# Modulated projection with shared and routed two-layer feed-forward experts

A Trainium2 kernel in Tile, and a series of changes to it. Each change is traced through the code, then its result is given.

The kernel projects the tokens with modulated weights in `z_unit`, runs a shared two-layer feed-forward block over them in `NU` units, and then runs routed units on token rows gathered per expert. Matrix products are built as seven block products, one level deep in `layer1_once` and two levels deep in `layer1_twice` and `layer2_twice`, with TensorE accumulating in PSUM and VectorE and ScalarE forming sums and activations. While the shared units run, hooks placed between their products prepare the experts' weights: `split_hooks` writes sums into `w1E`, `w2E`, `s2S` and `s2E`, and the DMAs listed in `copies` fill further DRAM blocks. Tiles of one tag share a fixed number of slots, and accesses to tiles, DRAM tiles included, are tracked, so a read waits for the writes that the code placed before it. A hook runs only if its key is one that the running unit looks up, in layer two through `at`.

## The inputs

The reference program's inputs, by name, type and shape:

~~~text
x: float32 [2, 2048, 512]
cond_1024: float32 [2, 512]
L0_cond_weight: float32 [512, 512]
L0_ffn_gate_w: float32 [2, 512]
L0_ffn_w1: float32 [2, 512, 2048]
L0_ffn_b1: float32 [2, 2048]
L0_ffn_w2: float32 [2, 2048, 512]
L0_ffn_b2: float32 [2, 512]
L0_ffn_sw1: float32 [512, 2048]
L0_ffn_sb1: float32 [2048]
L0_ffn_sw2: float32 [2048, 512]
L0_ffn_sb2: float32 [512]
~~~

## The kernel

This version passes the check below. Parts that the changes do not touch are left out, as marked.

~~~python
import math
from contextlib import ExitStack
import concourse.bass as bass
import concourse.tile as tile
from concourse import mybir
from concourse.bass import ts
from concourse._compat import with_exitstack
F32 = mybir.dt.float32
I32 = mybir.dt.int32
AF = mybir.ActivationFunctionType
ALU = mybir.AluOpType
@with_exitstack
def kernel_body(
    ctx: ExitStack,
    tc: tile.TileContext,
    xT: bass.AP,
    x: bass.AP,
    condT: bass.AP,
    cw: bass.AP,
    gate: bass.AP,
    w1: bass.AP,
    w2: bass.AP,
# ... lines 23 to 27 left out
):
    nc = tc.nc
    P = 128
    D, N = xT.shape
    B = condT.shape[2]
    E = gate.shape[0]
    H = sw1.shape[1]
    assert E == 2
    KD = D // P
    K2 = KD // 2
    T = 512
    NT = N // T
    TPB = NT // B
    NB = N // P
    HC = H // P
    H2 = HC // 2
    GC = 4
    NG = H // (GC * P)
    U = 2 * T
    NU = N // U
    NLARGE = NU - 1
    MID = NLARGE * U
    MID2 = MID + T
    SMALL = MID2 + 2 * P
    NSMALL = 3
    L = SMALL + NSMALL * P
    NS = L // P
    SCALE = 1.0 / math.sqrt(D)
    EPS = 1e-8
    TIE = 2.0 ** -25
# ... lines 58 to 60 left out
    const = ctx.enter_context(tc.tile_pool(name="const", bufs=1))
    wpool = ctx.enter_context(tc.tile_pool(name="wpool", bufs=3))
    work = ctx.enter_context(tc.tile_pool(name="work", bufs=1))
    dram = ctx.enter_context(tc.tile_pool(name="dram", bufs=1, space=bass.MemoryType.DRAM))
    psum = ctx.enter_context(tc.tile_pool(name="psum", bufs=4, space=bass.MemoryType.PSUM))
    def bank(tag, name):
        return psum.tile([P, T], F32, tag=tag, name=name)
    def io(name, shape=None):
        return work.tile(shape or [P, D], F32, tag="io", name=name, bufs=4)
    zs_all = work.tile([P, 7, K2, T], F32, tag="zs", name="zs_all")
    B11, T1, T2, T4, B21, B22, B12 = range(7)
    def zslot(i, W=T):
        return zs_all[:, i].rearrange("p k w -> p (k w)")[:, : K2 * W].rearrange("p (k w) -> p k w", k=K2)
    zD = dram.tile([N + P, D], F32, name="zD")
    zTD = [dram.tile([P, KD, U], F32, name=f"zTD{u}") for u in range(NU)]
    accD = dram.tile([N + P, D], F32, name="accD")
    s1W = dram.tile([H2, P, 14, P], F32, name="s1W")
    H4 = H2 // 2
    s2S = dram.tile([1, H4, P, 4, 2, D // 2], F32, name="s2S")
    s2E = dram.tile([E, H4, P, 4, 2, D // 2], F32, name="s2E")
    LV = ("A11", "A12", "A22", "S1", "S2", "S3", "S4")
    PARTS = ("a11", "S1", "S2", "S3", "S4", "a12", "a22")
    w1E = dram.tile([E, H4, P, 7, 7, P], F32, name="w1E")
    w2S = dram.tile([1, H4, P, 7, 4, P], F32, name="w2S")
    w2E = dram.tile([E, H4, P, 7, 4, P], F32, name="w2E")
    zeroR = dram.tile([E, D], F32, name="zeroR")
    cond_sb = const.tile([P, KD, B], F32, name="cond_sb")
    nc.sync.dma_start(cond_sb, condT)
    cw_sb = wpool.tile([P, KD, D], F32, tag="w2", name="cw_sb")
# ... lines 90 to 92 left out
    def load_xT(u, queue=nc.sync):
        xt[u] = work.tile([P, KD, U], F32, tag=f"h{u % 2}", name=f"xt{u}")
        for t in range(2):
            queue.dma_start(xt[u][:, :, ts(t, T)], xT_v[:, :, u * U + t * T : u * U + (t + 1) * T])
    ones = const.tile([P, P], F32, name="ones")
    nc.vector.memset(ones, 1.0)
    xt[0] = work.tile([P, KD, U], F32, tag="h0", name="xt0")
# ... lines 100 to 108 left out
    b1_sb = const.tile([P, E + 1, HC], F32, name="b1_sb")
    b2_sb = const.tile([P, KD, E + 1], F32, name="b2_sb")
    gate_sb = wpool.tile([P, E, D], F32, tag="w1a", name="gate_sb")
# ... lines 112 to 119 left out
    ident = const.tile([P, P], F32, name="ident")
# ... lines 121 to 125 left out
    before = const.tile([P, P], F32, name="before")
# ... lines 127 to 131 left out
    tok_i = const.tile([P, NB], I32, name="tok_i")
    nc.gpsimd.iota(tok_i, pattern=[[P, NB]], base=0, channel_multiplier=1)
    tok_f = const.tile([P, NB], F32, name="tok_f")
    nc.vector.tensor_copy(tok_f, tok_i)
    col_i = const.tile([P, P], I32, name="col_i")
    nc.gpsimd.iota(col_i, pattern=[[1, P]], base=0, channel_multiplier=0)
    col_f = const.tile([P, P], F32, name="col_f")
    nc.vector.tensor_copy(col_f, col_i)
    tokD = dram.tile([P * NS, 1], I32, name="tokD")
    idx = const.tile([P, NS], I32, name="idx")
    nc.gpsimd.iota(idx, pattern=[[0, NS]], base=N, channel_multiplier=1)
    def sums(o, a11, a12, a21, a22):
        s1, s2, s3, s4 = o
        nc.vector.tensor_add(s1, a21, a22)
        nc.vector.tensor_sub(s2, s1, a11)
        nc.vector.tensor_sub(s3, a11, a21)
        nc.vector.tensor_sub(s4, a12, s2)
# ... lines 149 to 154 left out
    ys = const.tile([P, KD, B], F32, name="ys")
    nc.vector.tensor_scalar_mul(ys, cond_sb, SCALE)
    ys2 = const.tile([P, KD, B], F32, name="ys2")
    nc.vector.tensor_mul(ys2, ys, ys)
    cws = work.tile([P, B, KD, D], F32, tag="O", name="cws")
    def modulate(b, parts=(slice(0, D),)):
        for part in parts:
            for k in range(KD):
                nc.vector.tensor_scalar_mul(cws[:, b, k, part], cw_sb[:, k, part], ys[:, k, b : b + 1])
    def halves(w):
        return [w[:, j * K2 : (j + 1) * K2, i * K2 * P : (i + 1) * K2 * P] for i in range(2) for j in range(2)]
    def sums0(b, tile):
        sums([tile[:, i] for i in range(4)], *halves(cws[:, b]))
        return tile
    modulate(0, (slice(0, half),))
    cwS = {0: wpool.tile([P, 4, K2, K2 * P], F32, tag="w2", name="cwS0")}
    cw2 = wpool.tile([P, KD, D], F32, tag="w2", name="cw2")
    dd = const.tile([P, KD, B], F32, name="dd")
    bsum = const.tile([P, KD], F32, name="bsum")
    def modulation_parts():
        for k in range(KD):
            nc.scalar.activation(cw2[:, k, :], cw_sb[:, k, :], AF.Square)
        var = const.tile([P, KD, B], F32, name="var")
# ... lines 178 to 180 left out
        vr = work.tile([P, D], F32, tag="zrow", name="vr", bufs=2)
# ... lines 182 to 187 left out
        root = const.tile([P, KD, B], F32, name="root")
        nc.scalar.activation(root, var, AF.Sqrt)
        d0 = const.tile([P, KD, B], F32, name="d0")
        nc.vector.reciprocal(d0, root)
        nt = const.tile([P, KD, B], F32, name="nt")
# ... lines 193 to 200 left out
    gdiff = work.tile([P, D], F32, tag="zrow", name="gdiff", bufs=2)
    def split_twice(todo):
        steps, held = [], {}
        def job(i, load, q, keep_sums, keep, keep_parts, then):
            def group(x, y):
                sums([y[:, : x(0, 0).shape[1], n] for n in range(4)],
                     x(0, 0), x(1, 0), x(0, 1), x(1, 1))
            def take():
                if i not in held:
                    held[i] = wpool.tile([P, 4, D], F32, tag="w2", name="jobr")
                    load(held[i])
                return held[i]
            def first():
                r = take()
                for f in loads[i + 1 : i + 3]:
                    f()
                S = held["S"] = [
                    work.tile([P, 2, 2, D // 2], F32, tag="cs", name=f"jobs{l}", bufs=2) for l in range(2)
                ]
                a, b = slice(0, D // 2), slice(D // 2, D)
                sums([S[l // 2][:, l % 2] for l in range(4)],
                     r[:, 0:2, a], r[:, 2:4, a], r[:, 0:2, b], r[:, 2:4, b])
                for l in range(2):
                    keep_sums(2 * l, S[l])
                    keep_parts(3 + 2 * l, 2, lambda k, m: S[l][:, :, k, m * P : D // 2])
            def of_sums(l):
                S = held["S"][l]
                if l == 0:
                    y = work.tile([P, 2, 4, P], F32, tag="zp", name="y0")
                else:
                    y = work.tile([P, 2, 4, P], F32, tag="cr", name="y1", bufs=2)
                group(lambda k, m: S[:, :, k, ts(m, P)], y)
                keep(3 + 2 * l, 2, y)
            def of_blocks(l0):
                r = held[i]
                if l0 == 0:
                    y = work.tile([P, 2, 4, P], F32, tag="cr", name="yb", bufs=2)
                else:
                    y = work.tile([P, 1, 4, P], F32, tag="zrow", name="yc", bufs=2)
                rj = r.rearrange("p (j k) d -> p j k d", k=2)
                if l0 == 0:
                    part = lambda k, m, to=D // 2: rj[:, :, k, m * P : to]
                    n = 2
                else:
                    part = lambda k, m, to=D: rj[:, 1:2, k, D // 2 + m * P : to]
                    n = 1
                group(lambda k, m: part(k, m, (l0 // 2) * (D // 2) + (m + 1) * P), y)
                keep(l0, n, y)
            loads.append(take)
            steps.append((4, first))
            steps.append((2.5, lambda: of_blocks(0)))
            steps.append((1.5, lambda: of_blocks(2)))
            if then:
                steps.append((4, lambda: then(q, held[i])))
            steps.append((2.5, lambda: of_sums(0)))
            steps.append((2.5, lambda: of_sums(1)))
        loads = []
        for i, j in enumerate(todo):
            job(i, *j)
        return loads[0], steps
    def job_w1(e, q):
        def load(r):
            for c in range(KD):
                nc.sync.dma_start(
                    r[:, c].rearrange("p (g h) -> p g h", h=P),
                    w1[e][ts(c, P), :].rearrange("p (g q h) -> q p g h", g=4, q=H4)[q],
                )
        def keep(l0, n, y):
            nc.sync.dma_start(w1E[e, q, :, l0 : l0 + n, 1:5], y)
        def keep_parts(l0, n, x):
            to = w1E[e, q, :, l0 : l0 + n]
            nc.sync.dma_start(to[:, :, 0], x(0, 0)[:, :, :P])
            nc.sync.dma_start(to[:, :, 5:7].rearrange("p l m h -> p l (m h)"), x(1, 0))
        return load, q, lambda l, S: None, keep, keep_parts, None
    def job_w2(src, q, dst, store, then):
        def load(r):
            nc.sync.dma_start(r, src.rearrange("(j k q p) d -> q p (j k) d", p=P, q=H4, k=2)[q])
        def keep_sums(l, S):
            nc.sync.dma_start(store[q, :, l : l + 2], S)
        def keep(l0, n, y):
            nc.sync.dma_start(dst[q, :, l0 : l0 + n], y)
        return load, q, keep_sums, keep, lambda l0, n, x: None, then
    part = {}
    rb1 = const.tile([P, E, HC], F32, name="rb1")
    zero_late = []
    def zeros_add(e, q, r):
        if q == 0:
            part[e] = work.tile([P, D], F32, tag="zrow", name=f"part{e}", bufs=2)
        for i in range(4):
            s = rb1[:, e, i * H4 + q : i * H4 + q + 1]
            if q == 0 and i == 0:
                nc.vector.tensor_scalar_mul(part[e], r[:, i, :], s)
            else:
                nc.vector.scalar_tensor_tensor(part[e], r[:, i, :], s, part[e], ALU.mult, add)
        if q == H4 - 1:
            zero_late.append(lambda: zeros_end(e))
    def zeros_end(e):
        pc = bank("pa", f"pcr{e}")
        nc.tensor.matmul(pc[:1, :D], ones[:, :1], part[e], start=True, stop=True)
        row = io(f"crow{e}")
        nc.vector.tensor_copy(row[:1, :], pc[:1, :D])
        nc.gpsimd.dma_start(zeroR[1 - e].unsqueeze(0), row[:1, :])
    split_jobs = [job_w2(sw2, q, w2S[0], s2S[0], None) for q in range(H4)]
    for e in range(E):
        for q in range(H4):
            split_jobs += [
                job_w1(e, q), job_w2(w2[e], q, w2E[e], s2E[e], lambda q, r, e=e: zeros_add(e, q, r))
            ]
    def split_hooks(n, wait):
        begin_first, steps = split_twice([split_jobs.pop(0) for _ in range(n)])
        total = sum(c for c, _ in steps)
        slots = 2 * (H2 - 1) - 2
        state = [0, 0.0]
        def step():
            for f in zero_late[:]:
                zero_late.remove(f)
                f()
            if state[0] == 0:
                begin_first()
            upto = total * max(0, state[0] - wait) / (slots - wait)
            state[0] += 1
            while steps and state[1] + steps[0][0] / 2 <= upto:
                cost, f = steps.pop(0)
                state[1] += cost
                f()
        hooks = {c: [step] for c in range(H2 - 1)}
        hooks.update({("in", c): [step] for c in range(H2 - 1)})
        return hooks
    score = const.tile([P, NB], F32, name="score")
    mask = const.tile([P, NB], F32, name="mask")
    zt = {}
    def rows_of(u, j, tag="pa"):
# ... lines 333 to 337 left out
        junk = work.tile([P, D], F32, tag="zp", name=f"junk{u}_{j}")
# ... lines 339 to 341 left out
        )
        nc.gpsimd.dma_start(zD[ts(c, P), :], zr)
    def z_sums(W=T, now=True):
        z = [zslot(i, W) for i in range(7)]
        steps = [
            lambda o=o, i=i, j=j: nc.vector.tensor_sub(z[o], z[i], z[j])
            for o, i, j in ((T1, B12, B11), (T2, B22, T1), (B12, B22, B12), (T4, B21, T2))
        ]
        if now:
            for f in steps:
                f()
        return steps
    def quarter_sums(t, x):
        Q = x.shape[2] // 2
# ... lines 356 to 360 left out
    def load_z(u, which=slice(0, 4)):
        for slot, k, t in ((B11, 0, 0), (B21, K2, 0), (B22, K2, T), (B12, 0, T))[which]:
            nc.gpsimd.dma_start(zslot(slot), zTD[u][:, k : k + K2, t : t + T])
    lo, hi, t0, t1 = slice(0, K2), slice(K2, KD), slice(0, T), slice(T, U)
    def z_unit(u):
        b = u * U // (N // B)
        x_ = xt[u]
        z_ = zt[u] = work.tile([P, KD, U], F32, tag=f"h{2 + u % 2}", name=f"zt{u}")
        rows = list(range(U // P)) if u > 0 else []
        a11, a12, a21, a22 = halves(cws[:, b])
        s1, s2, s3, s4 = (cwS[b][:, i] for i in range(4))
        x11, x12, x21, x22 = x_[:, lo, t0], x_[:, lo, t1], x_[:, hi, t0], x_[:, hi, t1]
        x1, x2, x4 = (
            work.tile([P, K2, T], F32, tag=tag, name=f"x{i}_{u}", bufs=2)
# ... lines 375 to 389 left out
        def temps(tag):
            return [work.tile([P, T], F32, tag=tag, name=f"z{tag}{u}_{i}", bufs=2) for i in range(K2)]
        def scaled(o, i, k):
            nc.scalar.mul(o, i, dd[:, k, b : b + 1])
        c1, u2, u3 = temps("s1"), temps("u2"), temps("u3")
        p1 = product("po", 1, a11, x11)
        for i in range(K2):
# ... lines 397 to 400 left out
        if u == 0:
            modulate(0, (slice(half, D),))
            nc.vector.tensor_add(s1, a21, a22)
            sub_(x1, x12, x11)
            sub_(s2, s1, a11)
            sub_(s3, a11, a21)
            sub_(x2, x22, x1)
# ... lines 408 to 416 left out
        def rest1():
            for i in range(K2):
                scaled(z_[:, i, t0], p1[i], i)
        def rest5(p5):
            for i in range(K2):
                nc.vector.tensor_add(z_[:, K2 + i, t1], p5[i], u3[i])
                scaled(z_[:, K2 + i, t1], z_[:, K2 + i, t1], K2 + i)
        if u == 0:
            p5 = product("po", 5, s1, x1)
            next(modulation)
        p6 = product("pa", 6, s2, x2)
# ... lines 428 to 440 left out
        if u > 0:
            p5 = product("po", 5, s1, x1)
        rest5(p5)
        if u == 0:
# ... lines 445 to 447 left out
        if u == 1:
            cwS[1] = sums0(1, wpool.tile([P, 4, K2, K2 * P], F32, tag="w2", name="cwS1"))
        p4 = product("pa", 4, a22, x4)
        for i in range(K2):
            nc.vector.tensor_add(z_[:, K2 + i, t0], p4[i], u3[i])
            scaled(z_[:, K2 + i, t0], z_[:, K2 + i, t0], K2 + i)
        nc.gpsimd.dma_start(zTD[u][:, :, t0], z_[:, :, t0])
        product("po", 3, s4, x22, p5)
        for i in range(K2):
            nc.vector.tensor_add(z_[:, i, t1], p5[i], u2[i])
            scaled(z_[:, i, t1], z_[:, i, t1], i)
        nc.gpsimd.dma_start(zTD[u][:, :, t1], z_[:, :, t1])
        for j in rows:
            rows_of(u - 1, j)
    def shared_a1(c):
        return sw1[:, ts(c, P)].rearrange("(k p) h -> p k h", p=P)
    def pair_tiles(name):
        return (
            wpool.tile([P, 8, P], F32, tag="w1a", name=f"wa{name}"),
            wpool.tile([P, 6, P], F32, tag="w1b", name=f"wb{name}"),
        )
# ... lines 469 to 474 left out
    def made_of(a1, keep=None):
        def made(c):
            wa, wb = pair_tiles(f"m_{c}")
            a21 = work.tile([P, K2, P], F32, tag="hs", name=f"a21_{c}", bufs=2)
# ... lines 479 to 519 left out
    def small(name, shape=None, dtype=F32):
        return const.tile(shape or [P, 1], dtype, name=name)
    def sort_parts():
# ... lines 523 to 564 left out
        NPC = NLARGE + 2 + NSMALL
# ... lines 566 to 574 left out
        def step(acc, r, at, by, name):
            jump = small(name, [P, NB])
            nc.vector.tensor_scalar(jump, r, at, by, ALU.is_ge, ALU.mult)
            nc.vector.tensor_add(acc, acc, jump)
        def line(name, of, by, plus):
            v = small(name)
            nc.vector.tensor_scalar(v, of, by, plus, ALU.mult, add)
            return v
# ... lines 583 to 634 left out
    def begin_late(n):
        for i in range(min(n, len(late))):
            if not isinstance(late[i], list):
                late[i] = [late[i]()]
# ... lines 639 to 643 left out
    def unit(name, W, src, bias, row, hooks, after):
        V = 2 * W
        def half_bank(tag, name):
            return bank(tag, name)[:, :W]
        weights, a2, d2, first_ws, split, split1 = src
        h11, h22, h12 = (
            work.tile([P, H2, W], F32, tag=f"h{i}", name=f"h{i}{name}") for i in (0, 1, 3)
        )
        h21 = None
        def end_before(part):
# ... lines 654 to 658 left out
            h21 = work.tile([P, H2, W], F32, tag="h2", name=f"h2{name}")
        Q = W // 2
        def quarter(x):
            return x.rearrange("p k w -> p (k w)").rearrange("p (c q) -> p c q", q=Q)
# ... lines 663 to 678 left out
        def layer1_once():
            ws = list(first_ws) + [weights(c) for c in range(len(first_ws), 2)]
            class Pair:
                def __init__(self, c):
                    self.c, self.w = c, ws[c][0]
                    self.s1, self.u2, self.u3 = (
                        work.tile([P, W], F32, tag=tag, name=f"{tag}{name}_{c}", bufs=2)
# ... lines 686 to 694 left out
                def relu(self, o, i, half):
                    hc = self.c + half * H2
                    nc.scalar.activation(o, i, AF.Relu, bias=bias[:, hc : hc + 1], scale=1.0)
                def p1(self):
                    self.product(self.b1, "A11", B11, True)
                    nc.scalar.copy(self.s1, self.b1)
                def p1_again(self):
                    nc.scalar.copy(self.b1, self.s1)
                def p2(self):
                    self.product(self.b1, "A12", B21)
                    self.relu(h11[:, self.c, :], self.b1, 0)
                def p5(self):
                    self.b5 = half_bank("po", f"p5{name}_{self.c}")
                    self.product(self.b5, "S1", T1, True)
                def p6(self):
                    self.product(self.b1, "S2", T2)
                    nc.scalar.copy(self.u2, self.b1)
                def p7(self):
                    self.product(self.b1, "S3", B12)
                    nc.scalar.copy(self.u3, self.b1)
                def c22(self):
                    nc.vector.tensor_add(h22[:, self.c, :], self.b5, self.u3)
                def p4(self):
                    self.product(self.b1, "A22", T4)
                    self.relu(h21[:, self.c, :], self.b1, 1)
                def end(self):
                    self.relu(h12[:, self.c, :], h12[:, self.c, :], 0)
                    self.relu(h22[:, self.c, :], h22[:, self.c, :], 1)
                def p3(self):
                    self.product(self.b5, "S4", B22)
                    nc.vector.tensor_add(h12[:, self.c, :], self.b5, self.u2)
# ... lines 726 to 781 left out
        def layer1_twice():
# ... lines 783 to 800 left out
            def halves_of(t):
                return t.rearrange("p (c q) -> p c q", c=2)
            class Operand1:
                def __init__(self, j, t=None):
                    x = zslot(plan(j)[1], W)
                    b11, b12, b21, b22 = x[:, 0, :Q], x[:, 0, Q:], x[:, 1, :Q], x[:, 1, Q:]
                    if t is None:
                        t = work.tile([P, 4, Q], F32, tag="cr", name=f"t{name}_{j}", bufs=2)
# ... lines 809 to 813 left out
            class Step:
                def __init__(self, n, x):
# ... lines 816 to 820 left out
                    self.s1, self.u2, self.u3 = (
                        work.tile([P, W], F32, tag=tag, name=f"{tag}{name}_{n}", bufs=2)
# ... lines 823 to 839 left out
                def p1(self):
                    self.product(self.b1, "a11", True)
                    nc.scalar.copy(self.s1, self.b1)
# ... lines 843 to 848 left out
                def p5(self):
                    self.b5 = bank("po", f"S1{name}_{self.n}")
                    self.product(self.b5, "S1", True)
                def p6(self):
                    self.product(self.b1, "S2")
                    nc.scalar.copy(self.u2, self.b1)
# ... lines 855 to 858 left out
                def p4(self):
                    self.product(self.b1, "a22")
                    if self.base:
                        tag = "cs" if self.n < len(steps) - 1 else "zrow"
                        t = work.tile([P, W], F32, tag=tag, name=f"c{name}_{self.n}", bufs=2)
# ... lines 864 to 868 left out
                def p3(self):
                    self.product(self.b5, "S4")
                    self.out2(1, self.b5, self.u2)
# ... lines 872 to 893 left out
            def more():
                state[0] += 1
                upto = min(len(beside), len(beside) * state[0] // (2 * len(steps) - 2))
                while state[1] < upto:
                    for f in beside[state[1]]:
                        f()
                    state[1] += 1
            def give(todo, n):
                for _ in range(min(n, len(todo))):
                    todo.pop(0)()
# ... lines 904 to 950 left out
            def ended():
                todo = relus + later
                relus.clear()
                later.clear()
                return todo
            def end_last():
                before.end()
                return ended()
# ... lines 959 to 964 left out
        o_t = work.tile([P, KD, V], F32, tag="O", name=f"o{name}")
        lo, hi, t0, t1 = slice(0, K2), slice(K2, KD), slice(0, W), slice(W, V)
        o11, o12, o21, o22 = o_t[:, lo, t0], o_t[:, lo, t1], o_t[:, hi, t0], o_t[:, hi, t1]
        def at(name):
            for f in hooks.get(name, ()):
                f()
        left, right = slice(0, D // 2), slice(D // 2, D)
        def layer2_once():
            def product(tag, j, wsrc, h, ps=None):
                w = wpool.tile([P, H2, D // 2], F32, tag="w2", name=f"w2{name}_{j}")
                for k, part in enumerate(wsrc):
                    n = H2 // len(wsrc)
                    nc.sync.dma_start(w[:, k * n : (k + 1) * n], part)
# ... lines 978 to 987 left out
            def block_sums(o, x0, x1):
                for c in range(0, H2, 2):
                    nc.vector.tensor_sub(o[:, c : c + 2, :], x0[:, c : c + 2, :], x1[:, c : c + 2, :])
            def tt(o, ps, v):
                for i in range(K2):
                    nc.vector.tensor_add(o[:, i], ps[i], v[:, i])
            def stt(o, ps, b, v):
                for i in range(K2):
                    nc.vector.scalar_tensor_tensor(o[:, i], ps[i], b[:, i : i + 1], v[:, i], add, add)
# ... lines 997 to 1024 left out
        def parts(l):
            if l[0] == "S":
                k0, k1 = d2(int(l[1]) - 1)
            else:
                blocks = a2(int(l[2]) - 1)[:, :, right if l == "A22" else left]
                k0, k1 = blocks[:, :H4, :], blocks[:, H4:, :]
            return k0[:, :, :P], k1, split(LV.index(l))
        def layer2_twice():
            c1, c2 = (work.tile([P, K2, W], F32, tag="cr", name=f"c{i}{name}", bufs=2) for i in range(2))
# ... lines 1034 to 1051 left out
            def seven_weights(step, l):
                a11, both, sums_of = parts(l)
                w = {}
                t = wpool.tile([P, H4, 4, P], F32, tag="w2", name=f"w2{name}_{step}_0")
                nc.sync.dma_start(t[:, :, 0], a11)
                nc.sync.dma_start(t[:, :, 1:], sums_of[:, :, :3])
                w.update({m: t[:, :, i] for i, m in enumerate(("a11", "S1", "S2", "S3"))})
                t = wpool.tile([P, 3 * H4 * P], F32, tag="w2", name=f"w2{name}_{step}_1")
                u = t[:, : 2 * H4 * P].rearrange("p (c d) -> p c d", d=2 * P)
                nc.sync.dma_start(u, both)
                w["a12"], w["a22"] = u[:, :, :P], u[:, :, P:]
                w["S4"] = t[:, 2 * H4 * P :].rearrange("p (c d) -> p c d", d=P)
                nc.sync.dma_start(w["S4"], sums_of[:, :, 3])
                return w
            class Seven:
                def __init__(self, step, l, x, o):
# ... lines 1068 to 1073 left out
                    self.s1, self.u2 = (
                        work.tile([P, Q], F32, tag=tag, name=f"{tag}{name}_{step}", bufs=2) for tag in ("s1", "u2")
                    )
                    self.u3 = work.tile([P, Q], F32, tag="u3q", name=f"u3{name}_{step}")
                    self.b1 = bank("pa", f"a11{name}_{step}")[:, :Q]
                def product(self, ps, m, start=False):
                    for c in range(H4):
                        nc.tensor.matmul(
                            ps, self.w[m][:, c, :], self.x.of[m][:, c, :],
                            start=(start and c == 0), stop=(c == H4 - 1), skip_group_check=not start,
                        )
                def next_sum(self, m, o, before):
# ... lines 1086 to 1092 left out
                def p1(self):
                    self.product(self.b1, "a11", True)
                    nc.scalar.copy(self.s1, self.b1)
                def p5(self):
                    self.b5 = bank("po", f"S1{name}_{self.step}")[:, :Q]
                    self.product(self.b5, "S1", True)
                def p6(self):
                    self.next_sum("S2", self.u2, self.s1)
                def p7(self):
                    self.next_sum("S3", self.u3, self.u2)
                def c22(self):
                    nc.vector.tensor_add(self.o22, self.b5, self.u3)
                def p4(self):
                    self.next_sum("a22", self.o21, self.u3)
                    if self.chain:
                        nc.scalar.copy(self.b1, self.s1)
                def p3(self):
                    self.product(self.b5, "S4")
                    nc.vector.tensor_add(self.o12, self.b5, self.u2)
                def p2(self):
                    self.product(self.b1, "a12")
                    nc.scalar.copy(self.o11, self.b1)
            before, asked = None, {1: seven_weights(1, "A11")}
            following = {1: (3, "S4"), 3: (2, "A12"), 2: (5, "S1"), 5: (7, "S3"), 7: (6, "S2"), 6: (4, "A22")}
            def seven(step, l, x, o, fill, from_=1):
                nonlocal before
                this = Seven(step, l, x, o)
                box["pace"] = this.s1
                relus = []
                if before is None and "first layer" in box:
                    last, relus, end_last = box.pop("first layer")
                    order = [this.p1, last.p4, this.p5, last.p3, this.p6, last.p2, this.p7]
                elif before is None:
                    order = [this.p1, this.p5, this.p6, this.p7]
                elif step == 4:
                    order = [this.p1, before.p4, this.p6, before.p3, before.p2, this.p7, this.p5, this.p4]
                else:
                    order = [this.p1, before.p4, before.p3, before.p2, this.p6, this.p5, this.p7]
                fill, done = list(fill), 0
                slots = min(7, len(order)) - from_ + 1
                both = [this.p5, this.p7]
                for n, f in enumerate(order, 1):
                    f()
                    if f in both:
                        both.remove(f)
                        if not both:
                            this.c22()
                    if relus is not None and before is None and n > 1:
                        if len(order) == 7 and n == 6:
                            relus += end_last()
                        for g in relus[:4]:
                            g()
                        del relus[:4]
                    upto = -(-len(fill) * max(0, n - from_ + 1) // slots)
                    for g in fill[done:upto]:
                        g()
                    done = max(done, upto)
                    if n == 4 and step in following:
                        asked[following[step][0]] = seven_weights(*following[step])
                    at(("n", step, n))
                before = this
            at("m0")
            rlo, rhi = row[:, :K2], row[:, K2:]
# ... lines 1156 to 1182 left out
    class Last:
        def __init__(self, zt, load1, load2):
            self.zt, self.load1, self.load2 = zt, load1, load2
            self.wa, self.S = {}, {}
            self.begun = 0
        def load(self):
            self.wa[self.begun] = self.load1(self.begun)
            self.begun += 1
        def weights(self, g):
            wa = self.wa[g]
            half = GC * P // 2
            return [wa[:, k : k + K2, h : h + half] for h in (0, half) for k in (0, K2)]
        def sums1(self, g):
            if g == 0:
                self.x = work.tile([P, H2, T], F32, tag="h3", name="lx")
            if g % 2:
                cs = [work.tile([P, 2, D], F32, tag="cs", name=f"lS{g}_{i}", bufs=2) for i in range(2)]
# ... lines 1200 to 1211 left out
        def run(self, name, bias, rows):
# ... lines 1213 to 1216 left out
            y = work.tile([P, H2, T], F32, tag="h2", name="ly")
# ... lines 1218 to 1240 left out
            for g in range(NG):
                wt = self.weights(g)
                S = self.S.pop(g)
                left1 = {"1": wt[0], "2": wt[1], "4": wt[3], "5": S[0], "6": S[1], "7": S[2], "3": S[3]}
                h = work.tile([P, GC, T], F32, tag=f"h{g % 2}", name=f"h{name}_{g}")
                hb = lambda i, j: h[:, 2 * i : 2 * i + 2, ts(j, P)]
                t1, t2 = (work.tile([P, D], F32, tag="u3", name=f"lu{g}_{i}", bufs=2) for i in range(2))
                s1, u2, u3, u4 = t1[:, : 2 * P], t1[:, 2 * P :], t2[:, : 2 * P], t2[:, 2 * P :]
                two = lambda v: v.rearrange("p (m t) -> p m t", m=2)
                banks = {}
# ... lines 1251 to 1268 left out
                def second_of(i):
                    if before is not None and order2[i] != "-":
                        second(order2[i], *before, g - 1)
# ... lines 1272 to 1279 left out
                first("1", "pa")
                nc.scalar.copy(s1, banks["1"])
                second_of(0)
                first("5", other)
# ... lines 1284 to 1330 left out
            t1 = work.tile([P, D], F32, tag="u3", name="lv", bufs=2)
# ... lines 1332 to 1357 left out
    def hosted(name, zt, load, bias, after):
        W = 2 * P
        po = []
        ws = [load(0, W)]
        def step(c):
# ... lines 1363 to 1367 left out
            h = work.tile([P, 2, P], F32, tag="hs", name=f"h{name}_{c}", bufs=2)
# ... lines 1369 to 1398 left out
            def then(pt):
                nc.vector.tensor_add(xr, pt, xr)
                nc.gpsimd.dma_start(accD[ts(c, P), :], xr)
# ... lines 1402 to 1410 left out
    def shared_weights(u):
        return made if u == 0 else stored(f"s{u}")
# ... lines 1413 to 1423 left out
    def begin(k):
# ... lines 1425 to 1428 left out
        b1p = work.tile([P, HC], F32, tag="b1p", name=f"b1p{k}", bufs=3)
        nc.sync.dma_start(b1p, b1T[bass.ds(ev, 1), :, :].rearrange("e p c -> p (e c)"))
        if pieces[k][1] >= T:
            zero = work.tile([P, KD], F32, tag="zc", name=f"zc{k}", bufs=2)
            nc.sync.dma_start(zero, zeroR[bass.ds(ev, 1), :].rearrange("e (k p) -> p (e k)", p=P))
        else:
            zero = work.tile([P, D], F32, tag="zrow", name=f"zrow{k}", bufs=2)
            nc.sync.dma_start(zero, zeroR[bass.ds(ev, 1), :].to_broadcast([P, D]))
        return ev, b1p, zero
    def gather(r, c):
        nc.gpsimd.indirect_dma_start(
            out=r, out_offset=None, in_=zD[:, :],
            in_offset=bass.IndirectOffsetOnAxis(ap=box["idx"][:, c : c + 1], axis=0),
        )
    def turn(name, rows, to, which=None):
        for q in range(KD) if which is None else which:
            pt = bank("pa", f"pst{name}_{q}")
            for j, r in enumerate(rows):
                nc.tensor.transpose(pt[:, ts(j, P)], r[:, ts(q, P)], ident)
            nc.scalar.copy(to(q), pt[:, : len(rows) * P])
    def prepare_unit(k):
        s0, n = pieces[k]
        W = n // 2
        slots = {(0, 0): B11, (1, 0): B21, (1, 1): B22, (0, 1): B12}
        def m0():
            rows = []
            for i in range(2):
                t = work.tile([P, 2, D], F32, tag="cs", name=f"rows{k}_{i}", bufs=2)
                rows += [t[:, 0], t[:, 1]]
            rows += [work.tile([P, D], F32, tag="u3", name=f"row{k}_{i}", bufs=2) for i in range(2)]
            rows += [io(f"zr{k}_{j}") for j in range(2)]
            rows = rows[: n // P]
            for j, r in enumerate(rows):
                gather(r, s0 // P + j)
            box["rows"] = rows
        def half(t, which):
            rows = box["rows"][t * (W // P) : (t + 1) * (W // P)]
            turn(f"{k}_{t}", rows, lambda q: zslot(slots[q // K2, t], W)[:, q % K2, :], which)
        def first_sums():
# ... lines 1468 to 1470 left out
            else:
                box["t"] = work.tile([P, 4, W // 2], F32, tag="cs", name=f"t{k}", bufs=2)
# ... lines 1473 to 1482 left out
    def prepare_rows(k, key, tile_of, at0, at1):
        s0, n = pieces[k]
        def first():
            zt = tile_of()
            rows = [io(f"zr{k}_{j}") for j in range(n // P)]
            for j, r in enumerate(rows):
                gather(r, s0 // P + j)
            box[key] = zt, rows, begin(k)
        def second():
            zt, rows, _ = box[key]
            per = T // n
            for q0 in range(0, KD, per):
                pt = bank("pa", f"pst{k}_{q0}")
                for q in range(q0, q0 + per):
                    for j, r in enumerate(rows):
                        at = (q - q0) * n + j * P
                        nc.tensor.transpose(pt[:, at : at + P], r[:, ts(q, P)], ident)
                nc.scalar.copy(zt[:, q0 : q0 + per, :n], pt.rearrange("p (q n) -> p q n", n=n))
        return {at0: [first], at1: [second]}
    def zp_tile():
        return work.tile([P, KD, 2 * P], F32, tag="zp", name="zp")
    def merge(*ds):
        out = {}
        for d in ds:
            for k, v in d.items():
                out.setdefault(k, []).extend(v)
        return out
    def routed_after(k, zero=None):
        def after(j):
            c = pieces[k][0] // P + j
            at = bass.IndirectOffsetOnAxis(ap=box["idx"][:, c : c + 1], axis=0)
            ar = io(f"ar{c}")
            nc.gpsimd.indirect_dma_start(out=ar, out_offset=None, in_=accD[:, :], in_offset=at)
            if zero is not None:
                nc.vector.tensor_add(ar, ar, zero)
            def then(pt):
                nc.vector.tensor_add(ar, pt, ar)
                nc.gpsimd.indirect_dma_start(out=out[:, :], out_offset=at, in_=ar, in_offset=None)
            return then
        return after
    LARGE, HALF, SMALLS = NLARGE, NLARGE + 1, NLARGE + 2
    def sort_step():
        next(sort, None)
# ... lines 1526 to 1536 left out
    def one_of(ev):
        return bass.ds(ev, 1)
    def first_weights(get, which=((0,), (1,), (2,)), make=False):
        def do():
            weights = get()
            box["ws"] = []
            for c in which:
                w = weights(*c)
                if len(w) == 3:
                    w[2]()
                box["ws"].append(w[:2])
        def first_make():
            w, make = box["ws"][0]
            make()
            box["ws"][0] = w, lambda: None
        return {("n", 6, 5): [do], ("n", 4, 4): [first_make]} if make else {("n", 6, 5): [do]}
    def next_routed(k):
        which = [(LV.index(l), g) for l, g in (("A11", 0), ("A11", 1), ("S2", 0))]
        return merge(prepare_unit(k), first_weights(
            lambda: routed_weights(k, box["b"][0]), which if k < NLARGE else ((0,), (1,)), k == NLARGE
        ))
    def next_small(k, at0=("n", 3, 1), at1=("n", 4, 8)):
        return prepare_rows(k, "zp", zp_tile, at0, at1)
    box["ws"] = [(w, lambda: None) for w, _ in first]
    for u in range(NU):
        hooks = split_hooks(5, 2 if u == 0 else 1)
        if u == 0:
            hooks = merge(hooks, {c: [sort_step] for c in [*range(1, H2 - 1), "m2"]})
        elif u < 3:
            hooks = merge(hooks, {k: [sort_step] for c in range(H2) for k in (("in", c), c)})
        if u == 2:
            hooks = merge(hooks, {"m2": [sort_step]})
        if u == 0:
            hooks = merge(hooks, {
                ("at", 0): [lambda: [rows_of(NU - 1, j) for j in range(2)]],
                ("in", 0): [lambda: [rows_of(NU - 1, j) for j in range(2, 4)]],
                0: [lambda: [rows_of(NU - 1, j) for j in range(4, 6)]],
                ("in", 1): [lambda: [rows_of(NU - 1, j) for j in range(6, U // P)]],
            })
        if u < NU - 1:
            hooks = merge(hooks, {
                ("n", 6, 7): [lambda: load_z(u + 1, slice(0, 3))],
                ("n", 4, 2): [lambda: load_z(u + 1, slice(3, 4))],
                ("n", 4, 7): [lambda: box.update(z=z_sums(now=False)), lambda: box["z"].pop(0)()],
                ("n", 4, 8): [lambda: box["z"].pop(0)()] * 3,
            })
        if u < 2:
            todo = (copies[: 3 * H2], copies[3 * H2 :])[u]
            paceD = dram.tile([6, T // 2], F32, name=f"pace{u}")
            def paced(i):
                return lambda: nc.gpsimd.dma_start(paceD[i : i + 1], box["pace"][:1, :])
            give = lambda to, of, engine: [lambda: engine.dma_start(to, of)]
            for i, step in enumerate((1, 3, 2, 5, 7, 6)):
                if u == 0:
                    for to, of in todo[5 * i : 5 * i + 5]:
                        hooks = merge(hooks, {("n", step, 4): give(to, of, nc.sync)})
                else:
                    for n, (to, of) in enumerate(todo[3 * i : 3 * i + 3]):
                        pos = ((2, 3, 4), (2, 4, 6), (2, 4, 6), (2, 4, 6), (2, 4, 6), (2, 4, 6))[i][n]
                        hooks = merge(hooks, {("n", step, pos): ([paced(i)] if n == 0 else []) + give(to, of, nc.gpsimd)})
        if u + 1 < NU:
            hooks = merge(hooks, first_weights(lambda: shared_weights(u + 1)))
        else:
            hooks = merge(hooks, next_routed(0), next_small(SMALLS))
        unit(f"s{u}", T, shared_src(u, box["ws"]), b1_sb[:, E, :], bsum, hooks, shared_after(u))
    def hosted_small(k):
        zp, _, (ev, b1s, zrow) = box["zp"]
        own = one_of(ev)
        def load(c, W):
            w = wpool.tile([P, KD * W + 2 * D], F32, tag="w2", name=f"ws{k}_{c}")
            nc.sync.dma_start(
                w[:, : KD * W].rearrange("p (k h) -> p k h", k=KD),
                w1[own, :, ts(c, W)].rearrange("e (k p) h -> p (e k) h", p=P),
            )
            nc.sync.dma_start(
                w[:, KD * W :].rearrange("p (c d) -> p c d", c=2),
                w2[own, ts(c, W), :].rearrange("e (c p) d -> p (e c) d", p=P),
            )
            return w
        return hosted(f"r{k}", zp[:, :, :P], load, b1s, routed_after(k, zrow))
    def last_hooks():
        def begin_last():
# ... lines 1619 to 1625 left out
            def load2(g):
                c = wpool.tile([P, GC, D], F32, tag="w2", name=f"w2l_{g}")
                nc.sync.dma_start(c, w2[one, ts(g, GC * P), :].rearrange("e (c p) d -> p (e c) d", p=P))
                return c
            box["last"] = Last(zt, load1, load2)
# ... lines 1631 to 1637 left out
    for k in range(NLARGE + 1):
        ev, b1p, zcol = box["b"]
        one = one_of(ev)
        src = (
            routed_weights(k, ev),
            lambda j: w2.rearrange("e (i c p) d -> e i p c d", p=P, i=2)[one, j].rearrange(
                "e p c d -> p (e c) d"
            ),
            lambda s: [s2E[one, :, :, s, k].rearrange("e q p d -> p (e q) d") for k in range(2)],
            box["ws"],
            (lambda l: w2E[one, :, :, l].rearrange("e q p m d -> p (e q) m d")) if k < NLARGE else None,
            k < NLARGE,
        )
        if k < NLARGE:
            hooks = merge(hosted_small(SMALLS + k), next_routed(k + 1))
        else:
            hooks = merge(next_small(HALF, "m1", "m3"), last_hooks())
        if k + 1 < NLARGE:
            hooks = merge(hooks, next_small(SMALLS + k + 1))
        unit(f"r{k}", pieces[k][1] // 2, src, b1p, zcol, hooks, routed_after(k))
    def last_rows():
        zrow = box["zp"][2][2]
        out_rows = []
        for j in range(2):
            c = pieces[HALF][0] // P + j
            at = bass.IndirectOffsetOnAxis(ap=box["idx"][:, c : c + 1], axis=0)
            ar = io(f"ar{c}")
            nc.gpsimd.indirect_dma_start(out=ar, out_offset=None, in_=accD[:, :], in_offset=at)
            out_rows.append((ar, lambda ar=ar: nc.vector.tensor_add(ar, ar, zrow), lambda ar=ar, at=at: nc.gpsimd.indirect_dma_start(
                out=out[:, :], out_offset=at, in_=ar, in_offset=None
            )))
        return out_rows
    box["last"].run("l", box["zp"][2][1], last_rows)
def kernel(x, cond_1024, L0_cond_weight, L0_ffn_gate_w, L0_ffn_w1, L0_ffn_b1,
# ... lines 1672 to 1676 left out
    B, S, D = a["x"].shape
    P = 128
    KD = D // P
    E, H = a["L0_ffn_b1"].shape
    def rows_to_partitions(m):
        return m.reshape(m.shape[0], -1, P).transpose(2, 1, 0)
    b1 = np.concatenate([a["L0_ffn_b1"], a["L0_ffn_sb1"][None]], 0)
    b2 = np.concatenate([a["L0_ffn_b2"], a["L0_ffn_sb2"][None]], 0)
    ins = [
# ... lines 1686 to 1690 left out
        ("w1", a["L0_ffn_w1"]),
        ("w2", a["L0_ffn_w2"]),
        ("sw1", a["L0_ffn_sw1"]),
        ("sw2", a["L0_ffn_sw2"]),
# ... lines 1695 to 1699 left out
    for name, v in ins:
        v = np.ascontiguousarray(v)
        arrays[name] = v
        args.append(nc.dram_tensor(name, v.shape, mybir.dt.from_np(v.dtype), kind="ExternalInput").ap())
    args.append(nc.dram_tensor("out", (B * S + P, D), F32, kind="ExternalOutput").ap())
# ... lines 1705 to 1710 left out
~~~

## The check

Each version is built for the chip and then run in the instruction-level simulator with its race detector on. The run must end, and the outputs must be finite and agree with the reference within bounds. A version can fail by a data race (a PSUM bank conflict among them), a semaphore race, a deadlock, NaN or inf, wrong values, a read of memory that it has not written, or a refusal by the build. The simulator fills memory that was never written with NaN and refuses most reads of bytes that still belong to an earlier tile. Tile gives a tile its slot at its first write; tiles of one tag take their slots in the order in which the code first writes them, while other ready work may be reordered; a deadlock over slots is found when the kernel is built.

## Change 1, to the kernel above

~~~diff
--- before.py
+++ after.py
@@ -301,11 +301,11 @@
         nc.vector.tensor_copy(row[:1, :], pc[:1, :D])
         nc.gpsimd.dma_start(zeroR[1 - e].unsqueeze(0), row[:1, :])
     split_jobs = [job_w2(sw2, q, w2S[0], s2S[0], None) for q in range(H4)]
+    split_jobs += [job_w1(e, q) for e in range(E) for q in range(H4)]
     for e in range(E):
-        for q in range(H4):
-            split_jobs += [
-                job_w1(e, q), job_w2(w2[e], q, w2E[e], s2E[e], lambda q, r, e=e: zeros_add(e, q, r))
-            ]
+        split_jobs += [
+            job_w2(w2[e], q, w2E[e], s2E[e], lambda q, r, e=e: zeros_add(e, q, r)) for q in range(H4)
+        ]
     def split_hooks(n, wait):
         begin_first, steps = split_twice([split_jobs.pop(0) for _ in range(n)])
         total = sum(c for c, _ in steps)
~~~

The change reorders split_jobs so that every job_w1 comes before the w2 jobs of both experts, which now follow one another. Two things are to be checked: whether part[0] is released by zeros_end before part[1] and the yc tiles need its "zrow" slot, and whether each five-job group from split_hooks still writes its w1E, w2E, s2E and zeroR blocks before the routed units read them.

`part[e]` takes one of two `"zrow"` slots; its last reader is the matmul in `zeros_end`. Each `yc` is freed by the `keep` store of its own step, so the other slot serves every `yc` in turn. The units pop 5·NU of 5·H4 jobs, and `if u == 2` implies NU ≥ 3, so H2 ≥ 6 and `slots` ≥ 8. One `step()` advances `upto` by at most 85/7, about 12.1. After the last `zeros_add` of expert 0, the next `yc` needs `upto` 14.25 higher, and `part[1]` comes later still. A fresh `step()` therefore runs `zeros_end(0)` first, and the slot is free.

The set of jobs and the final job are the same. The hooks give 2·(H2 - 1) = `slots` + 2 calls: at `state[0]` = `slots`, `upto` equals `total` and every step has run, and one more call runs `zeros_end(1)`. All `job_w1` entries lie in the first 3·H4, none later than before. In the last shared unit `next_small(SMALLS)` reads `zeroR` through `begin` at `("n", 3, 1)` and `next_routed(0)` loads weights at `("n", 6, 5)`, both behind these pair hooks, so every block is written before its tracked read.

Verdict: it passes the check.

Result: the version passed the check.

## Change 2, on top of change 1

~~~diff
--- before.py
+++ after.py
@@ -1117,7 +1117,6 @@
             def seven(step, l, x, o, fill, from_=1):
                 nonlocal before
                 this = Seven(step, l, x, o)
-                box["pace"] = this.s1
                 relus = []
                 if before is None and "first layer" in box:
                     last, relus, end_last = box.pop("first layer")
@@ -1582,9 +1581,6 @@
             })
         if u < 2:
             todo = (copies[: 3 * H2], copies[3 * H2 :])[u]
-            paceD = dram.tile([6, T // 2], F32, name=f"pace{u}")
-            def paced(i):
-                return lambda: nc.gpsimd.dma_start(paceD[i : i + 1], box["pace"][:1, :])
             give = lambda to, of, engine: [lambda: engine.dma_start(to, of)]
             for i, step in enumerate((1, 3, 2, 5, 7, 6)):
                 if u == 0:
@@ -1592,8 +1588,7 @@
                         hooks = merge(hooks, {("n", step, 4): give(to, of, nc.sync)})
                 else:
                     for n, (to, of) in enumerate(todo[3 * i : 3 * i + 3]):
-                        pos = ((2, 3, 4), (2, 4, 6), (2, 4, 6), (2, 4, 6), (2, 4, 6), (2, 4, 6))[i][n]
-                        hooks = merge(hooks, {("n", step, pos): ([paced(i)] if n == 0 else []) + give(to, of, nc.gpsimd)})
+                        hooks = merge(hooks, {("n", step, ((2, 3, 4), (5, 6, 7), (5, 6, 7), (5, 6, 7), (5, 6, 7), (2, 6, 7))[i][n]): give(to, of, nc.gpsimd)})
         if u + 1 < NU:
             hooks = merge(hooks, first_weights(lambda: shared_weights(u + 1)))
         else:
~~~

The change deletes box["pace"], paceD and the paced DMAs, and moves most of the second shared unit's gpsimd copies to later positions within their steps. Two things are to be checked: whether seven reaches every new ("n", step, pos) key, so that each copy is issued, and whether the copies, beside that unit's job_w1 stores, are ordered by their own tracked accesses without the pace.

`for n, f in enumerate(order, 1)` ends each entry with `at(("n", step, n))`. Step 1 gets positions 2, 3, 4, and both lists possible while `before is None` hold at least four entries. Steps 3, 2, 5, 7 and 6 follow with `before` set and `step == 4` false, so each runs the seven-entry list ending in `this.p7` and reaches positions up to 7. The slices `todo[3 * i : 3 * i + 3]` are untouched; all 18 places fire and the same copies are issued.

A paced DMA read a row of `s1` and wrote `paceD`, which no copy touches. It delayed issue only; the Trainium skill's DMA page says DMAs sharing a queue are not ordered by it. Each copy keeps its `to` and `of`, from which its waits are built. `job_w1` stores parts 1:5 of levels 0 to 2 and all parts of levels 3 to 6, on pair hooks ahead of layer two. What it leaves in `w1E`, three parts of each of levels 0 to 2 for E experts, makes 18 sets, one for each place. The last copy sits at `("n", 6, 7)` of unit 1; `if u == 2` places a unit behind it, and `next_routed(0)` belongs to the last unit. Writers precede readers.

Verdict: it passes the check.

Result: the version passed the check.

## Change 3, to the kernel above

~~~diff
--- before.py
+++ after.py
@@ -1117,7 +1117,6 @@
             def seven(step, l, x, o, fill, from_=1):
                 nonlocal before
                 this = Seven(step, l, x, o)
-                box["pace"] = this.s1
                 relus = []
                 if before is None and "first layer" in box:
                     last, relus, end_last = box.pop("first layer")
@@ -1582,9 +1581,6 @@
             })
         if u < 2:
             todo = (copies[: 3 * H2], copies[3 * H2 :])[u]
-            paceD = dram.tile([6, T // 2], F32, name=f"pace{u}")
-            def paced(i):
-                return lambda: nc.gpsimd.dma_start(paceD[i : i + 1], box["pace"][:1, :])
             give = lambda to, of, engine: [lambda: engine.dma_start(to, of)]
             for i, step in enumerate((1, 3, 2, 5, 7, 6)):
                 if u == 0:
@@ -1592,8 +1588,7 @@
                         hooks = merge(hooks, {("n", step, 4): give(to, of, nc.sync)})
                 else:
                     for n, (to, of) in enumerate(todo[3 * i : 3 * i + 3]):
-                        pos = ((2, 3, 4), (2, 4, 6), (2, 4, 6), (2, 4, 6), (2, 4, 6), (2, 4, 6))[i][n]
-                        hooks = merge(hooks, {("n", step, pos): ([paced(i)] if n == 0 else []) + give(to, of, nc.gpsimd)})
+                        hooks = merge(hooks, {("n", step, ((2, 3, 4), (5, 6, 7), (5, 6, 7), (5, 6, 7), (5, 6, 7), (2, 6, 7))[i][n]): give(to, of, nc.gpsimd)})
         if u + 1 < NU:
             hooks = merge(hooks, first_weights(lambda: shared_weights(u + 1)))
         else:
~~~

The change removes the small paced DMAs into paceD with the box["pace"] entry, and gives the gpsimd copies of unit 1 new, mostly later positions. Two things are to be checked: whether no copy relied on a paced DMA for its order against its source's writers or its destination's readers, and whether each new ("n", step, pos) key is one that seven calls in that unit.

`paced(i)` issued one DMA from `box["pace"][:1, :]`, a row of the SBUF tile `s1`, into row i of `paceD`. `paceD` was a DRAM tile of its own, and neither it nor `s1` is the `to` or `of` of a copy. The paced DMA could hold back issue on the gpsimd queue, but the Trainium skill's DMA page gives completion order only to a semaphore wait, not to a shared queue. Each copy's waits come from its own two accesses, which stay the same, and `s1` merely loses one reader of its two-slot tag. No order rested on the pace.

`seven` calls `at(("n", step, n))` for n from 1 to `len(order)`. With `before is None`, step 1 has four or seven entries, and its positions are 2, 3, 4. After it `before = this`, so steps 3, 2, 5, 7 and 6 take the last list, of seven entries, which covers 5, 6, 7 and 2, 6, 7. All 18 keys fire in unit 1. `next_routed(0)` is hooked only when `u + 1 < NU` is false, and `if u == 2` shows that this is a later unit, so the 18 sets that `job_w1` leaves in `w1E`, three parts of each of levels 0 to 2 for E experts, are filled first.

Verdict: it passes the check.

Result: the version passed the check.

## Change 4, on top of change 3

~~~diff
--- before.py
+++ after.py
@@ -1588,7 +1588,7 @@
                         hooks = merge(hooks, {("n", step, 4): give(to, of, nc.sync)})
                 else:
                     for n, (to, of) in enumerate(todo[3 * i : 3 * i + 3]):
-                        hooks = merge(hooks, {("n", step, ((2, 3, 4), (5, 6, 7), (5, 6, 7), (5, 6, 7), (5, 6, 7), (2, 6, 7))[i][n]): give(to, of, nc.gpsimd)})
+                        hooks = merge(hooks, {("n", step, 5 + n if i < 5 else (2, 5, 6)[n]): give(to, of, nc.gpsimd)})
         if u + 1 < NU:
             hooks = merge(hooks, first_weights(lambda: shared_weights(u + 1)))
         else:
~~~

The change replaces the table of positions for unit 1's gpsimd copies with 5 + n for the first five steps and (2, 5, 6) for the last. Two things are to be checked: whether the order list that seven runs for step 1 in that unit is long enough to reach positions 5 to 7, and whether every block those copies fill is written before a routed unit reads it.

Step 1 enters `seven` with `before` None. The seven-entry list there needs `"first layer" in box`, an entry carrying `end_last`, a function of `layer1_twice`. Shared units ask for weights by one index, `((0,), (1,), (2,))`, the form `weights(c)` of `layer1_once`; the (level, group) form belongs to `k < NLARGE`. Unit 1 therefore runs `[this.p1, this.p5, this.p6, this.p7]`, and `at` receives `("n", 1, 1)` to `("n", 1, 4)`. The hooks for i = 0 now sit at positions 5, 6, 7. `hooks.get(name, ())` never asks for them and raises nothing, so `todo[0:3]` is not issued; the other 15 places are reached.

In `w1E`, `keep` writes parts 1:5 of all seven levels, and `keep_parts` writes parts 0 and 5:7 of levels 3 to 6. Parts a11, a12, a22 of A11, A12, A22 remain for the copies: 3 · 3 · E = 18 plane sets, one for each of the 18 places. Three stay unwritten. Routed units, which ask for `("A11", 0), ("A11", 1)` first, load NaN from `w1E`.

Verdict: it produces NaN or inf.

Result: the version produced NaN or inf.

~~~text
NonfiniteError: w1E_81 has 32768 nan elements, 25%
~~~

## Change 5, on top of change 3

~~~diff
--- before.py
+++ after.py
@@ -1117,6 +1117,7 @@
             def seven(step, l, x, o, fill, from_=1):
                 nonlocal before
                 this = Seven(step, l, x, o)
+                box["pace"] = this.s1
                 relus = []
                 if before is None and "first layer" in box:
                     last, relus, end_last = box.pop("first layer")
@@ -1579,16 +1580,6 @@
                 ("n", 4, 7): [lambda: box.update(z=z_sums(now=False)), lambda: box["z"].pop(0)()],
                 ("n", 4, 8): [lambda: box["z"].pop(0)()] * 3,
             })
-        if u < 2:
-            todo = (copies[: 3 * H2], copies[3 * H2 :])[u]
-            give = lambda to, of, engine: [lambda: engine.dma_start(to, of)]
-            for i, step in enumerate((1, 3, 2, 5, 7, 6)):
-                if u == 0:
-                    for to, of in todo[5 * i : 5 * i + 5]:
-                        hooks = merge(hooks, {("n", step, 4): give(to, of, nc.sync)})
-                else:
-                    for n, (to, of) in enumerate(todo[3 * i : 3 * i + 3]):
-                        hooks = merge(hooks, {("n", step, ((2, 3, 4), (5, 6, 7), (5, 6, 7), (5, 6, 7), (5, 6, 7), (2, 6, 7))[i][n]): give(to, of, nc.gpsimd)})
         if u + 1 < NU:
             hooks = merge(hooks, first_weights(lambda: shared_weights(u + 1)))
         else:
~~~

The change deletes the block that issues the DMAs listed in copies during the first two shared units, and stores this.s1 in box["pace"] again. Two things are to be checked: whether every part of w1E and the other DRAM buffers that later units read still has a writer without copies, and whether the box["pace"] reference leaves the release of the "s1" slots unchanged.

The deleted loop hung `copies[: 3 * H2]` on `("n", step, 4)` of unit 0, ending no later than `("n", 6, 4)`. One position on, `("n", 6, 5)`, `first_weights(lambda: shared_weights(u + 1))` fetches pairs 0, 1 and 2 for unit 1, and `shared_weights` gives `stored(f"s{u}")` for every u but 0. `s1W` holds, for each of H2 pairs, 14 planes: seven factors of two planes. Four factors are sums formed by `made`; the three raw ones, A11, A12, A22, are the three copies per pair, 3·H2 in all. With these gone, the raw planes of `s1W` are still the initial NaN when unit 0 loads them into the pair tiles, and `p1` would multiply by `"A11"`.

`w1E` suffers too: `keep_parts` leaves parts 0 and 5:7 of levels 0 to 2 to the other copies. That read waits for `next_routed(0)` in the last shared unit, so `s1W` is met first.

`box["pace"] = this.s1` stores a Python reference. A slot's release follows the instructions that access the tile, and this adds none, so the two `"s1"` slots turn over unchanged.

Verdict: it produces NaN or inf.

Result: the version produced NaN or inf.

~~~text
NonfiniteError: s1W_78 has 32768 nan elements, 25%
~~~
